# A change to a kernel

A Trainium2 kernel in raw Bass. Each change is traced through the code before it is run; then its result is given, and at the end why.

## The inputs

The reference program's inputs, by name, type and shape:

~~~text
x: float32 [128, 128, 256]
adj: int32 [128, 128, 128]
L0_gnn_weight: float32 [3, 256, 256]
L0_gnn_w_ih: float32 [768, 256]
L0_gnn_w_hh: float32 [768, 256]
L0_gnn_b_ih: float32 [768]
L0_gnn_b_hh: float32 [768]
L1_gnn_W: float32 [256, 256]
L1_gnn_a: float32 [1, 512]
~~~

## The kernel

This version passes the check below. Parts that the changes do not touch are left out, as marked.

~~~python
from contextlib import ExitStack
import concourse.bass as bass
from concourse import mybir
F32 = mybir.dt.float32
F32R = mybir.dt.float32r
F16 = mybir.dt.float16
I32 = mybir.dt.int32
ALU = mybir.AluOpType
ACT = mybir.ActivationFunctionType
AX_X = mybir.AxisListType.X
AX_XY = mybir.AxisListType.XY
AX_XYZ = mybir.AxisListType.XYZ
P = 128
D = 256
KC = D // P
GROUP = 4
T = GROUP * P
LAYERS = 3
GATES = 3 * KC
ALPHA = 0.2
EPS = 1e-5
MASKED = -1e30
HSCALE = 2048.0
NSCALE = 16.0
VSCALE = 16.0
PSCALE = 16384.0
# ... lines 27 to 30 left out
SIDE = {
# ... lines 32 to 72 left out
    (5, 7): [("split_gnn", 1, 1), ("first_transpose", 1, 0, 1), ("first_transpose", 1, 1, 1), ("apply_att", 0, 0)],
    (1, 6): [("scores", 0, -1)],
    (3, 6): [("scores", 1, -1)],
    (4, 1): [("softmax", 1, -1)],
# ... lines 77 to 82 left out
    24: [("neighbours", 0, 0)],
    28: [("neighbours", 0, 1)],
}
HEAD = [("apply_gnn", 1), ("split_gnn", 1), ("first_transpose", 1, 0),
        ("first_transpose", 1, 1)]
# ... lines 88 to 103 stand in the diff
    return p * 4 + 2 * a + c + 1
def per_graph(p, a, b):
    return p * 8 + 4 * a + b + 1
def per_gate(p, a, layer, c):
# ... lines 108 to 113 stand in the diff
    if not (isinstance(count, int) and count < 1):
        engine.wait_ge(semaphore, count)
def graph_blocks(nc, x, adj, weight, w_ih, w_hh, b_ih, b_hh, att_w, att_a, out):
    graphs = x.shape[0]
    pairs = graphs // (2 * GROUP)
    assert x.shape[1:] == (P, D) and weight.shape[0] == LAYERS and graphs == pairs * 2 * GROUP
    ctx = ExitStack()
    with ctx:
        def sb(name, shape, dtype):
            return ctx.enter_context(nc.sbuf_tensor(name, shape, dtype))
        def sem(name):
            return ctx.enter_context(nc.semaphore(name))
        ident = sb("ident", [P, P], F32)
        wi_hi = sb("wi_hi", [P, LAYERS, KC, 3 * D], F16)
# ... lines 128 to 132 left out
        c12 = sb("c12", [P, 2, D], F32)
# ... lines 134 to 140 left out
        down_gate, down_half, down_att = (down[:, i:i + 1] for i in range(3))
        consts = sb("consts", [P, 4, GROUP], F32)
        quarter, per_d, eps, minus_half = (consts[:, i, :] for i in range(4))
        def both(name, shape, dtype):
            return [sb(f"{name}{a}", shape, dtype) for a in range(2)]
# ... lines 146 to 149 left out
        ht = both("ht", [P, KC, T], F32)
# ... lines 151 to 153 left out
        relu_gnn = sb("relu_gnn", [P, GROUP, D], F32)
        def bank(name):
            return ctx.enter_context(nc.psum_tensor(name, [P, 512], F32))
        nb_bank, t_bank = bank("nb_bank"), bank("t_bank")
        KINDS = ("gnn", "att")
        stats = {k: sb(f"stats_{k}", [P, GROUP, 6], F32) for k in KINDS}
        ln_all = {k: sb(f"ln_{k}", [P, 11, GROUP], F32) for k in KINDS}
        ln = {k: [ln_all[k][:, i, :] for i in range(11)] for k in KINDS}
# ... lines 162 to 164 left out
        adj_s_ready, first_h_lo_ready = sem("adj_s_ready"), sem("first_h_lo_ready")
        stats_ready = {k: sem(f"stats_{k}_ready") for k in KINDS}
        ln_step = {k: sem(f"ln_step_{k}") for k in KINDS}
        LN_STEPS = 10
        nb_hi_ready, nb_lo_ready, nb_done, x1_ready = sem("nb_hi_ready"), sem("nb_lo_ready"), sem("nb_done"), sem("x1_ready")
# ... lines 170 to 172 left out
        out_v = out.rearrange("(n b) t d -> n t b d", b=GROUP)
        adj_v = adj.rearrange("(n b) s t -> n s b t", b=GROUP)
        def dram_group(view, index):
            return view[bass.ds(index, 1)].rearrange("n t b d -> (n t) b d")
# ... lines 177 to 219 left out
        def norm_factors(pool, kind, p, a, last_read):
            base = (per_group(p, a) - 1) * LN_STEPS
            st = stats[kind]
            total, gap, m2, gap2, gap2_4, m2_d, var, rstd, scaled, shift, var_eps = ln[kind]
            step = ln_step[kind]
            pool.wait_ge(stats_ready[kind], per_group(p, a))
            wait_reached(pool, last_read, per_group(p, a) - 1)
            nc.gpsimd.tensor_tensor(total, st[:, :, 1], st[:, :, 4], ALU.add).then_inc(step, 1)
            nc.gpsimd.tensor_tensor(gap, st[:, :, 1], st[:, :, 4], ALU.subtract).then_inc(step, 1)
            nc.gpsimd.tensor_tensor(m2, st[:, :, 2], st[:, :, 5], ALU.add).then_inc(step, 1)
            pool.wait_ge(step, base + 2)
            nc.gpsimd.tensor_tensor(scaled, total, minus_half, ALU.mult)
            nc.gpsimd.tensor_tensor(gap2, gap, gap, ALU.mult).then_inc(step, 1)
            pool.wait_ge(step, base + 3)
            nc.gpsimd.tensor_tensor(m2_d, m2, per_d, ALU.mult).then_inc(step, 1)
            pool.wait_ge(step, base + 4)
            nc.gpsimd.tensor_tensor(gap2_4, gap2, quarter, ALU.mult).then_inc(step, 1)
            pool.wait_ge(step, base + 6)
            nc.gpsimd.tensor_tensor(var, gap2_4, m2_d, ALU.add).then_inc(step, 1)
            pool.wait_ge(step, base + 7)
            nc.gpsimd.tensor_tensor(var_eps, var, eps, ALU.add).then_inc(step, 1)
            pool.wait_ge(step, base + 8)
            nc.gpsimd.tensor_tensor(rstd, var_eps, minus_half, ALU.pow).then_inc(step, 1)
            pool.wait_ge(step, base + 9)
            nc.gpsimd.tensor_tensor(shift, scaled, rstd, ALU.mult).then_inc(step, 1)
        def products(bank_ap, terms, start=True, stop=True):
            todo = [m for w_hi, w_lo, d_hi, d_lo in terms for m in ((w_hi, d_hi), (w_hi, d_lo), (w_lo, d_hi))]
            for i, (w, d) in enumerate(todo):
                last = nc.tensor.matmul(bank_ap, w, d, start=start and i == 0,
                                        stop=stop and i == len(todo) - 1)
            return last
# ... lines 251 to 278 left out
        with ExitStack() as setup:
            def tmp(name, shape, dtype=F32):
                return setup.enter_context(nc.sbuf_tensor(name, shape, dtype))
# ... lines 282 to 301 left out
            hi_ready = setup.enter_context(nc.semaphore("hi_ready"))
# ... lines 303 to 340 left out
            with nc.Block() as block:
# ... lines 342 to 432 left out
                def _(dve):
# ... lines 434 to 466 left out
                    def fill(n, *which):
# ... lines 468 to 471 left out
                        hi, lo, scale = split_target(*which)
# ... lines 473 to 494 left out
        x_res = both("x_res", [P, GROUP, D], F32)
        x_out = both("x_out", [P, GROUP, D], F32)
        adj_att = both("adj_att", [P, GROUP, P], I32)
        u_hi = both("u_hi", [P, GROUP, D], F16)
        u_lo = both("u_lo", [P, GROUP, D], F16)
        s12 = both("s12", [P, GROUP, 2], F32)
        row_scale = both("row_scale", [P, GROUP], F32)
        relu_att = sb("relu_att", [P, GROUP, D], F32)
        dot_terms = sb("dot_terms", [P, GROUP, 2, D], F32)
        vt_hi = sb("vt_hi", [P, KC, T], F16)
        vt_lo = sb("vt_lo", [P, KC, T], F16)
        hn_b = [sb(f"hn_b{c}", [P, T], F32) for c in range(2)]
# ... lines 507 to 511 left out
        score = sb("score", [P, GROUP, P], F32)
        prob = sb("prob", [P, GROUP, P], F32)
        prob_s = sb("prob_s", [P, 2, GROUP, P], F16)
        pt_s = sb("pt_s", [P, 2, GROUP, P], F16)
        row_max = sb("row_max", [P, GROUP], F32)
        minus_max = sb("minus_max", [P, GROUP], F32)
        row_sum = sb("row_sum", [P, GROUP], F32)
        row_inv = sb("row_inv", [P, GROUP], F32)
        row_live = sb("row_live", [P, GROUP], F32)
        hn_bank, r_bank, in_bank, z_bank = bank("hn_bank"), bank("r_bank"), bank("in_bank"), bank("z_bank")
# ... lines 522 to 533 stand in the diff
        hn_done, r_done, in_done = sem("hn_done"), sem("r_done"), sem("in_done")
        res_t_done = sem("res_t_done")
        gather_done, s2_done, attend_done = sem("gather_done"), sem("s2_done"), sem("attend_done")
        pt_landed = [sem(f"pt_landed{a}") for a in range(2)]
        hn_ready, tanh_r_ready, n_ready, tanh_z_ready = (sem("hn_ready"), sem("tanh_r_ready"), sem("n_ready"),
                                                         sem("tanh_z_ready"))
        ht_hi_ready = sem("ht_hi_ready")
        relu_att_ready = sem("relu_att_ready")
        u_hi_ready, vt_hi_ready, prob_ready, prob_hi_ready = (sem("u_hi_ready"), sem("vt_hi_ready"),
                                                               sem("prob_ready"), sem("prob_hi_ready"))
        rn_ready, n_pre_ready, diff_ready, zdiff_ready, h_ready = (sem("rn_ready"), sem("n_pre_ready"),
                                                                   sem("diff_ready"), sem("zdiff_ready"),
                                                                   sem("h_ready"))
        ht_lo_ready = sem("ht_lo_ready")
        u_lo_ready, vt_lo_ready, prob_lo_ready = sem("u_lo_ready"), sem("vt_lo_ready"), sem("prob_lo_ready")
        dots_ready = sem("dots_ready")
        mask_ready, sum_ready, leaky_ready, masked_ready, max_ready, minus_max_ready = (
            sem("mask_ready"), sem("sum_ready"), sem("leaky_ready"), sem("masked_ready"), sem("max_ready"),
            sem("minus_max_ready"))
        inv_ready, row_scale_ready, out_ready = sem("inv_ready"), sem("row_scale_ready"), sem("out_ready")
# ... lines 554 to 561 left out
        def all_pairs(engine, gate, side):
# ... lines 563 to 566 left out
            with engine.Fori(1, pairs - 1) as p:
                slots(p, gate, side)
            slots(pairs - 1, gate, side)
            for stage, *which in TAIL:
                if stage in side:
                    side[stage](pairs - 1, *which)
        with nc.Block() as block:
            @block.sync
            def _(sp):
                def store(p, a):
# ... lines 577 to 582 stand in the diff
                    sp.dma_start(x_res[a][:], dram_group(x_v, index)).then_inc(x_res_loaded[a], 16)
                    wait_reached(sp, mask_ready, per_group(p - 1, a))
                    sp.dma_start(adj_att[a][:], dram_group(adj_v, index)).then_inc(adj_att_loaded[a], 16)
                def transpose(p, a, layer, c):
                    sp.wait_ge(ht_lo_ready, per_later_layer(p, a, layer, c))
                    sp.sem_inc(sp_step, 1)
                    sp.dma_start_transpose(h_s[a][:, c].rearrange("p s b t -> p (s b) t"),
                                           ht_s[layer % 2][a][:, c].rearrange("p s t -> p (s t)")).then_inc(
                                               h_landed[layer - 1][a][c], 16)
                def probs_transpose(p, a):
                    sp.wait_ge(prob_lo_ready, per_group(p, a))
                    sp.sem_inc(sp_step, 1)
                    wait_reached(sp, gather_done, per_chunk(p, a, 0) - 1)
                    sp.sem_inc(sp_step, 1)
                    sp.dma_start_transpose(pt_s[:].rearrange("p s b t -> p (s b) t"),
# ... lines 598 to 607 stand in the diff
                    n = per_gate(p, a, layer, c)
                    row = {"hn": 4, "r": 0, "in": 4, "z": 2}[name] + c
                    cols = slice(row * P, (row + 1) * P)
                    from_h = [(wh_hi[:, k, cols], wh_lo[:, k, cols], ht_s[layer % 2][a][:, k, 0, :],
# ... lines 612 to 614 left out
                    if name == "hn":
                        if c == 0 and layer == 0:
                            for k in range(KC):
                                pe.wait_ge(first_ht_landed[a][k], per_load(p))
                        elif c == 0:
                            pe.wait_ge(ht_lo_ready, per_later_layer(p, a, layer, 1))
                        wait_reached(pe, hn_ready, n - 1)
                        products(hn_bank[:], from_h).then_inc(hn_done, 1)
                    elif name == "r":
                        wait_reached(pe, tanh_r_ready, n - 1)
                        products(r_bank[:], from_h, stop=False)
                        if c == 0:
                            pe.wait_ge(nb_lo_ready, per_gate(p, a, layer, 1))
                        products(r_bank[:], from_nb, start=False).then_inc(r_done, 1)
                    elif name == "in":
                        wait_reached(pe, n_pre_ready, n - 1)
                        products(in_bank[:], from_nb).then_inc(in_done, 1)
                    else:
                        wait_reached(pe, tanh_z_ready, n - 1)
                        products(z_bank[:], from_h + from_nb).then_inc(z_done, 1)
                def columns_of(source, b):
# ... lines 636 to 698 stand in the diff
                    n = per_gate(p, a, layer, c)
                    if name == "hn":
                        act.wait_ge(hn_done, n)
                        wait_reached(act, rn_ready, n - 2)
                        nc.scalar.activation(hn_b[c][:], hn_bank[:], ACT.Identity,
                                             bias=b_hn[:, c:c + 1], scale=down_gate).then_inc(hn_ready, 1)
                    elif name == "r":
                        act.wait_ge(r_done, n)
                        wait_reached(act, rn_ready, n - 2)
                        nc.scalar.activation(tanh_r[c][:], r_bank[:], ACT.Tanh, bias=b_rz[:, c:c + 1],
                                             scale=down_half).then_inc(tanh_r_ready, 1)
                    elif name == "z":
                        act.wait_ge(n_pre_ready, n)
                        wait_reached(act, h_ready, n - 2)
                        nc.scalar.activation(n_out[c][:], n_pre[c][:], ACT.Tanh,
                                             bias=bih[:, 4 + c:5 + c]).then_inc(n_ready, 1)
                        act.wait_ge(z_done, n)
                        wait_reached(act, zdiff_ready, n - 2)
                        nc.scalar.activation(tanh_z[c][:], z_bank[:], ACT.Tanh, bias=b_rz[:, 2 + c:3 + c],
                                             scale=down_half).then_inc(tanh_z_ready, 1)
# ... lines 719 to 722 left out
                def apply_att(p, a):
# ... lines 724 to 727 left out
                def split_att(p, a):
                    wait_reached(act, gather_done, per_chunk(p, 0, 0) - 1)
                    act.wait_ge(relu_att_ready, per_group(p, a))
                    nc.scalar.activation(u_hi[a][:], relu_att[:], ACT.Copy, scale=HSCALE).then_inc(u_hi_ready, 1)
                def softmax(p, a):
                    act.wait_ge(minus_max_ready, per_group(p, a))
                    for b in range(GROUP):
                        last = nc.scalar.activation(prob[:, b, :], score[:, b, :], ACT.Exp,
                                                    bias=minus_max[:, b:b + 1], accum_out=row_sum[:, b:b + 1])
                    last.then_inc(prob_ready, 1)
                def split_probs(p, a):
                    act.wait_ge(prob_ready, per_group(p, a))
                    if a == 1:
                        act.wait_ge(pt_landed[0], per_load(p))
# ... lines 742 to 758 stand in the diff
                    n = per_gate(p, a, layer, c)
                    if name == "r":
                        dve.wait_ge(hn_ready, n)
                        dve.wait_ge(tanh_r_ready, n)
                        wait_reached(dve, n_ready, n - 2)
                        nc.vector.scalar_tensor_tensor(n_pre[c][:], tanh_r[c][:], 1.0, hn_b[c][:], ALU.add,
                                                       ALU.mult).then_inc(rn_ready, 1)
                    elif name == "in":
                        dve.wait_ge(rn_ready, n)
                        dve.wait_ge(in_done, n)
                        nc.vector.scalar_tensor_tensor(n_pre[c][:], in_bank[:], down_gate, n_pre[c][:], ALU.mult,
                                                       ALU.add).then_inc(n_pre_ready, 1)
                def update(p, a, layer, c):
                    n = per_gate(p, a, layer, c)
                    dve.wait_ge(n_ready, n)
                    wait_reached(dve, h_ready, n - 2)
                    if layer == 0:
                        dve.wait_ge(ht_ready, per_chunk(p, a, c))
                    nc.vector.scalar_tensor_tensor(diff[c][:], ht[a][:, c, :], 1.0 / HSCALE if layer == 0 else 1.0,
                                                   n_out[c][:], ALU.mult, ALU.subtract).then_inc(diff_ready, 1)
                    dve.wait_ge(diff_ready, n)
                    dve.wait_ge(tanh_z_ready, n)
                    nc.vector.scalar_tensor_tensor(diff[c][:], tanh_z[c][:], 1.0, diff[c][:], ALU.add,
                                                   ALU.mult).then_inc(zdiff_ready, 1)
                    dve.wait_ge(zdiff_ready, n)
                    nc.vector.scalar_tensor_tensor(ht[a][:, c, :], diff[c][:], 0.5, n_out[c][:], ALU.mult,
                                                   ALU.add).then_inc(h_ready, 1)
                def split_state(p, a, layer, c):
                    q = layer % 2
                    dve.wait_ge(ht_hi_ready, per_later_layer(p, a, layer, c))
                    nc.vector.scalar_tensor_tensor(ht_s[q][a][:, c, 1, :], ht[a][:, c, :], HSCALE, ht_s[q][a][:, c, 0, :],
# ... lines 790 to 802 stand in the diff
                    wait_reached(dve, gather_done, per_chunk(p, 0, 0) - 1)
                    nc.vector.scalar_tensor_tensor(u_lo[a][:], relu_att[:], HSCALE, u_hi[a][:], ALU.mult,
                                                   ALU.subtract).then_inc(u_lo_ready, 1)
                def dots(p, a, half):
                    for b in (2 * half, 2 * half + 1):
                        for i in range(2):
                            last = nc.vector.tensor_tensor_reduce(dot_terms[:, b, i, :], relu_att[:, b, :],
                                                                  c12[:, i, :], 1.0, 0.0, ALU.mult, ALU.add,
                                                                  s12[a][:, b, i:i + 1])
                    if half == 1:
                        last.then_inc(dots_ready, 1)
                def scores(p, a):
                    n = per_group(p, a)
                    dve.wait_ge(adj_att_loaded[a], per_load(p))
                    wait_reached(dve, prob_lo_ready, n - 1)
                    nc.vector.tensor_scalar(prob[:], adj_att[a][:], 0.0, MASKED, ALU.is_equal,
# ... lines 819 to 825 stand in the diff
                    nc.vector.scalar_tensor_tensor(score[:], score[:], ALPHA, score[:], ALU.mult,
                                                   ALU.max).then_inc(leaky_ready, 1)
                    dve.wait_ge(leaky_ready, n)
                    dve.wait_ge(mask_ready, n)
                    nc.vector.tensor_tensor(score[:], score[:], prob[:], ALU.add).then_inc(masked_ready, 1)
                    dve.wait_ge(masked_ready, n)
                    nc.vector.tensor_reduce(row_max[:], score[:], AX_X, ALU.max).then_inc(max_ready, 1)
                    dve.wait_ge(max_ready, n)
                    nc.vector.tensor_scalar(minus_max[:], row_max[:], -1.0, None, ALU.mult).then_inc(minus_max_ready, 1)
                def split_probs(p, a):
                    n = per_group(p, a)
                    dve.wait_ge(prob_ready, n)
                    nc.vector.tensor_scalar(row_live[:], row_max[:], 0.5 * MASKED, down_att, ALU.is_gt, ALU.mult)
                    nc.vector.reciprocal(row_inv[:], row_sum[:]).then_inc(inv_ready, 1)
                    dve.wait_ge(inv_ready, n)
                    nc.vector.tensor_tensor(row_scale[a][:], row_live[:], row_inv[:],
                                            ALU.mult).then_inc(row_scale_ready, 1)
# ... lines 843 to 872 stand in the diff
                    pool.wait_ge(first_ht_landed[a][c], per_load(p))
# ... lines 874 to 885 stand in the diff
    import numpy as _np
    import concourse.bacc as _bacc
    from concourse import mybir as _mybir
    from concourse.bass_utils import run_bass_kernel_spmd as _run
# ... lines 890 to 899 left out
~~~

## The check

Each version is built for the chip and then run in the instruction-level simulator with its race detector on. The run must end, and the outputs must be finite and agree with the reference within bounds. A version can fail by a data race, a semaphore race, a deadlock, NaN or inf, wrong values, a read of memory that it has not written, or a refusal by the build. The simulator fills memory that was never written with NaN and refuses most reads of bytes that still belong to an earlier tile.

## Change 1, to the kernel above

~~~diff
--- before.py
+++ after.py
@@ -88,16 +88,22 @@
 LAST_SLOT_SIDE = {
     (5, 0): [("residual", 0, 0, 0), ("update", 0, 2, 1, 0)],
     (5, 1): [("gather", 1, 1, -1), ("attend", 1, 0, -1)],
-    (5, 2): [("residual", 0, 1, 0), ("stats_att", 0, 0)],
+    (5, 2): [("residual", 0, 1, 0), ("stats_att", 0, 0), ("tail_norm", 0, 0)],
     (5, 3): [("attend", 1, 1, -1), ("load_att", 1, 0), ("store", 1, -1)],
-    (5, 4): [("update", 1, 2, 0, 0), ("apply_att", 0, 0)],
-    (5, 5): [("split_att", 0, 0)],
+    (5, 4): [("update", 1, 2, 0, 0), ("tail_apply", 0, 0), ("tail_u_hi", 0, 0), ("tail_dots", 0, 0, 0)],
+    (5, 5): [("tail_mask", 0, 0)],
+    (5, 6): [("tail_dots", 0, 1, 0)],
 }
-TAIL = [("update", 1, 2, 1), ("residual", 1, 0), ("residual", 1, 1), ("stats_att", 1), ("dots", 0, 0),
-        ("dots", 0, 1), ("scores", 0), ("apply_att", 1), ("split_att", 1), ("softmax", 0), ("dots", 1, 0),
-        ("dots", 1, 1), ("split_probs", 0), ("probs_transpose", 0), ("scores", 1), ("gather", 0, 0), ("gather", 0, 1),
-        ("softmax", 1), ("attend", 0, 0), ("split_probs", 1), ("probs_transpose", 1), ("attend", 0, 1), ("store", 0), ("gather", 1, 0),
-        ("gather", 1, 1), ("attend", 1, 0), ("attend", 1, 1), ("store", 1)]
+TAIL = [("update", 1, 2, 1), ("residual", 1, 0), ("tail_row", 0, 0), ("tail_row", 0, 1), ("residual", 1, 1),
+        ("stats_att", 1), ("tail_norm", 1), ("tail_mask", 1), ("tail_apply", 1), ("tail_u_hi", 1),
+        ("tail_scores", 0, 0), ("tail_softmax", 0, 0), ("tail_dots", 1, 0), ("tail_row", 1, 0), ("tail_dots", 1, 1),
+        ("tail_row", 1, 1), ("tail_probs", 0, 0), ("tail_pt_hi", 0, 0), ("tail_scores", 0, 1), ("tail_softmax", 0, 1),
+        ("tail_scores", 1, 0), ("tail_softmax", 1, 0), ("tail_pt_lo", 0, 0), ("tail_probs", 0, 1), ("tail_pt_hi", 0, 1),
+        ("tail_scores", 1, 1), ("tail_softmax", 1, 1), ("tail_u_lo", 0), ("tail_pt_lo", 0, 1), ("tail_probs", 1, 0),
+        ("tail_pt_hi", 1, 0), ("tail_gather", 0, 0), ("tail_pt_lo", 1, 0), ("tail_gather", 0, 1), ("tail_probs", 1, 1),
+        ("tail_pt_hi", 1, 1), ("tail_u_lo", 1), ("tail_scale", 0), ("tail_attend", 0, 0), ("tail_pt_lo", 1, 1),
+        ("tail_attend", 0, 1), ("tail_gather", 1, 0), ("tail_gather", 1, 1), ("tail_scale", 1), ("tail_store", 0, 0),
+        ("tail_store", 0, 1), ("tail_attend", 1, 0), ("tail_attend", 1, 1), ("tail_store", 1, 0), ("tail_store", 1, 1)]
 def per_group(p, a):
     return p * 2 + a + 1
 def per_chunk(p, a, c):
@@ -108,6 +114,8 @@
     return p * 12 + 4 * layer + 2 * a + c + 1
 def per_later_layer(p, a, layer, c):
     return p * 8 + 4 * (layer - 1) + 2 * a + c + 1
+def per_half(a, half):
+    return 2 * a + half + 1
 def per_load(p):
     return p * 16 + 16
 def wait_reached(engine, semaphore, count):
@@ -522,12 +530,30 @@
         w_bank, s_bank = bank("w_bank"), bank("s_bank")
         def after_gates(p):
             return isinstance(p, int) and p == pairs - 1
-        def scores_bank(p, a):
-            return (s_bank, hn_bank)[a] if after_gates(p) else t_bank
-        def gather_bank(p, half):
-            return (s_bank, r_bank if after_gates(p) else w_bank)[half]
-        def attend_bank(p, half):
-            return (z_bank, nb_bank)[half] if after_gates(p) else (s_bank, w_bank)[half]
+        def residual_bank(p, a, c):
+            return in_bank if after_gates(p) and a == 1 and c == 1 else t_bank
+        attention_banks = (s_bank, w_bank)
+        tail_row_banks = (s_bank, hn_bank)
+        tail_prob_banks = (r_bank, t_bank)
+        tail_gather_banks = ((s_bank, w_bank), (hn_bank, in_bank))
+        tail_attend_banks = ((z_bank, nb_bank), (s_bank, w_bank))
+        tail_relu = (relu_att, relu_gnn)
+        tail_score = (score, hn_b[0][:].rearrange("p (b t) -> p b t", b=GROUP))
+        tail_prob = (prob, hn_b[1][:].rearrange("p (b t) -> p b t", b=GROUP))
+        tail_pt = (pt_s, prob_s)
+        tail_max, tail_neg, tail_sum, tail_inv, tail_live = (both(f"tail_{what}", [P, GROUP], F32) for what in
+                                                             ("max", "neg", "sum", "inv", "live"))
+        tail_relu_ready, tail_dots_ready, tail_mask_ready = (sem("tail_relu_ready"), sem("tail_dots_ready"),
+                                                             sem("tail_mask_ready"))
+        tail_norm_step, tail_norm_ready, tail_row_done = (sem("tail_norm_step"), sem("tail_norm_ready"),
+                                                          sem("tail_row_done"))
+        tail_masked_ready, tail_sum_ready, tail_leaky_ready = (sem("tail_masked_ready"), sem("tail_sum_ready"),
+                                                               sem("tail_leaky_ready"))
+        tail_max_ready, tail_neg_ready, tail_prob_ready = (sem("tail_max_ready"), sem("tail_neg_ready"),
+                                                           sem("tail_prob_ready"))
+        tail_var_ready, tail_rstd_ready = sem("tail_var_ready"), sem("tail_rstd_ready")
+        tail_turned, tail_pt_hi_ready, tail_pt_lo_ready, tail_inv_ready = (
+            sem("tail_turned"), sem("tail_pt_hi_ready"), sem("tail_pt_lo_ready"), sem("tail_inv_ready"))
         x_res_loaded = [sem(f"x_res_loaded{a}") for a in range(2)]
         adj_att_loaded = [sem(f"adj_att_loaded{a}") for a in range(2)]
         out_stored = [sem(f"out_stored{a}") for a in range(2)]
@@ -577,6 +603,11 @@
                     index = sp.snap(p * 2 + a)
                     sp.wait_ge(out_ready, per_chunk(p, a, 1))
                     sp.dma_start(dram_group(out_v, index), x_out[a][:]).then_inc(out_stored[a], 16)
+                def tail_store(p, a, half):
+                    sp.wait_ge(out_ready, per_chunk(p, a, half))
+                    graphs = slice(2 * half, 2 * half + 2)
+                    sp.dma_start(dram_group(out_v, 2 * p + a)[:, graphs, :], x_out[a][:, graphs, :]).then_inc(
+                        out_stored[a], 16)
                 def load_att(p, a):
                     index = sp.snap(p * 2 + a)
                     wait_reached(sp, out_ready, per_chunk(p - 1, a, 1))
@@ -598,10 +629,11 @@
                                            prob_s[:].rearrange("p s b t -> p (s b t)")).then_inc(pt_landed[a], 16)
                 all_pairs(sp, lambda *step: None, {
                     "load_gnn": lambda p, a: load_gnn(sp, p, a), "store": store, "load_att": load_att,
+                    "tail_store": tail_store,
                     "probs_transpose": probs_transpose,
                     "transpose": transpose, "first_transpose": lambda *which: first_transpose_sp(sp, *which)})
                 for a in range(2):
-                    sp.wait_ge(out_stored[a], per_load(pairs - 1))
+                    sp.wait_ge(out_stored[a], per_load(pairs - 2) + 32)
             @block.tensor
             def _(pe):
                 def gate(p, a, layer, name, c):
@@ -636,63 +668,91 @@
                     return source[:, b * P:(b + 1) * P]
                 def residual(p, a, c):
                     pe.wait_ge(h_ready, per_gate(p, a, LAYERS - 1, c))
-                    wait_reached(pe, x1_ready, per_chunk(p, a, c) - 1)
+                    if not (after_gates(p) and a == 1 and c == 1):
+                        wait_reached(pe, x1_ready, per_chunk(p, a, c) - 1)
                     if a == 0 and c == 0:
                         wait_reached(pe, sum_ready, per_group(p - 1, 1))
+                    if after_gates(p) and a == 1 and c == 1:
+                        pe.wait_ge(n_pre_ready, per_gate(p, 1, LAYERS - 1, 1))
                     for b in range(GROUP):
-                        last = nc.tensor.transpose(t_bank[:, b * P:(b + 1) * P], ht[a][:, c, b * P:(b + 1) * P], ident[:])
+                        last = nc.tensor.transpose(residual_bank(p, a, c)[:, b * P:(b + 1) * P],
+                                                   ht[a][:, c, b * P:(b + 1) * P], ident[:])
                     last.then_inc(res_t_done, 1)
                 def scores(p, a):
                     pe.wait_ge(dots_ready, per_group(p, a))
-                    if after_gates(p) and a == 1:
-                        pe.wait_ge(hn_ready, per_gate(p, 1, LAYERS - 1, 1))
-                    elif after_gates(p):
-                        pe.wait_ge(out_ready, per_chunk(p - 1, 1, 0))
-                    elif a == 1:
+                    if a == 1:
                         pe.wait_ge(sum_ready, per_group(p, 0))
                     else:
                         pe.wait_ge(x1_ready, per_chunk(p, 1, 1))
                     for b in range(GROUP):
-                        last = nc.tensor.transpose(scores_bank(p, a)[:, b * P:(b + 1) * P],
+                        last = nc.tensor.transpose(t_bank[:, b * P:(b + 1) * P],
                                                    s12[a][:, b, 1:2].broadcast_to([P, P]), ident[:])
                     last.then_inc(s2_done, 1)
-                def gather(p, a, half):
-                    n = per_chunk(p, a, half)
-                    pe.wait_ge(u_lo_ready, per_group(p, a))
-                    pe.wait_ge(pt_landed[a], per_load(p))
-                    if after_gates(p) and half == 1:
-                        pe.wait_ge(tanh_r_ready, per_gate(p, 1, LAYERS - 1, 1))
-                        if a == 1:
-                            pe.wait_ge(vt_lo_ready, n - 2)
-                    elif not after_gates(p):
-                        wait_reached(pe, out_ready, n - 2 + (half == 0))
-                    else:
-                        pe.wait_ge(sum_ready, per_group(p, a))
+                def gather_products(banks, pt, a, half):
                     for k in range(KC):
                         for i in range(2):
                             b = 2 * half + i
-                            target = gather_bank(p, half)[:, (2 * k + i) * P:(2 * k + i + 1) * P]
+                            target = banks[half][:, (2 * k + i) * P:(2 * k + i + 1) * P]
                             cols = slice(k * P, (k + 1) * P)
                             last = products(target, [(u_hi[a][:, b, cols], u_lo[a][:, b, cols],
-                                                      pt_s[:, 0, b, :], pt_s[:, 1, b, :])])
-                    last.then_inc(gather_done, 1)
-                def attend(p, a, half):
-                    n = per_chunk(p, a, half)
-                    pe.wait_ge(vt_lo_ready, n)
-                    if after_gates(p) and a == 0:
-                        pe.wait_ge(tanh_z_ready, per_gate(p, 1, LAYERS - 1, 1))
-                        pe.wait_ge(nb_lo_ready, per_gate(p, 1, LAYERS - 1, 1))
-                    elif after_gates(p):
-                        pe.wait_ge(out_ready, n - 2)
+                                                      pt[:, 0, b, :], pt[:, 1, b, :])])
+                    return last
+                def gather(p, a, half):
+                    pe.wait_ge(u_lo_ready, per_group(p, a))
+                    pe.wait_ge(pt_landed[a], per_load(p))
+                    wait_reached(pe, out_ready, per_chunk(p, a, 0) - 1)
+                    gather_products(attention_banks, pt_s, a, half).then_inc(gather_done, 1)
+                def attend_products(banks, half):
                     for i in range(2):
                         nodes = slice((2 * half + i) * P, (2 * half + i + 1) * P)
-                        last = products(attend_bank(p, half)[:, i * D:(i + 1) * D],
+                        last = products(banks[half][:, i * D:(i + 1) * D],
                                         [(vt_hi[:, k, nodes], vt_lo[:, k, nodes], wa_hi[:, k, :], wa_lo[:, k, :])
                                          for k in range(KC)])
-                    last.then_inc(attend_done, 1)
+                    return last
+                def attend(p, a, half):
+                    pe.wait_ge(vt_lo_ready, per_chunk(p, a, half))
+                    attend_products(attention_banks, half).then_inc(attend_done, 1)
+                def tail_row(p, a, half):
+                    pe.wait_ge(tail_dots_ready, per_half(a, half))
+                    if a == 0:
+                        pe.wait_ge(out_ready, per_chunk(p - 1, 1, 0))
+                    else:
+                        pe.wait_ge(hn_ready, per_gate(p, 1, LAYERS - 1, 1))
+                    for b in (2 * half, 2 * half + 1):
+                        last = nc.tensor.transpose(tail_row_banks[a][:, b * P:(b + 1) * P],
+                                                   s12[a][:, b, 1:2].broadcast_to([P, P]), ident[:])
+                    last.then_inc(tail_row_done, 1)
+                def tail_probs(p, a, half):
+                    pe.wait_ge(tail_prob_ready, per_half(a, half))
+                    if a == 0:
+                        pe.wait_ge(tanh_r_ready, per_gate(p, 1, LAYERS - 1, 1))
+                    else:
+                        pe.wait_ge(x1_ready, per_chunk(p, 1, 0))
+                    for b in (2 * half, 2 * half + 1):
+                        last = nc.tensor.transpose(tail_prob_banks[a][:, b * P:(b + 1) * P], tail_prob[a][:, b, :],
+                                                   ident[:])
+                    last.then_inc(tail_turned, 1)
+                def tail_gather(p, a, half):
+                    pe.wait_ge(u_lo_ready, per_group(p, a))
+                    pe.wait_ge(tail_pt_lo_ready, per_half(a, half))
+                    if half == 0:
+                        pe.wait_ge(tail_sum_ready, per_half(a, 1))
+                    elif a == 0:
+                        pe.wait_ge(out_ready, per_chunk(p - 1, 1, 1))
+                    else:
+                        pe.wait_ge(x1_ready, per_chunk(p, 1, 1))
+                    gather_products(tail_gather_banks[a], tail_pt[a], a, half).then_inc(gather_done, 1)
+                def tail_attend(p, a, half):
+                    pe.wait_ge(vt_lo_ready, per_chunk(p, a, half))
+                    if a == 0 and half == 0:
+                        pe.wait_ge(tanh_z_ready, per_gate(p, 1, LAYERS - 1, 1))
+                    elif a == 0:
+                        pe.wait_ge(nb_lo_ready, per_gate(p, 1, LAYERS - 1, 1))
+                    attend_products(tail_attend_banks[a], half).then_inc(attend_done, 1)
                 all_pairs(pe, gate, {
                     "residual": residual, "neighbours": lambda *which: neighbours_pe(pe, *which), "gather": gather,
-                    "scores": scores, "attend": attend})
+                    "scores": scores, "attend": attend, "tail_row": tail_row, "tail_probs": tail_probs,
+                    "tail_gather": tail_gather, "tail_attend": tail_attend})
             @block.scalar
             def _(act):
                 def gate(p, a, layer, name, c):
@@ -742,17 +802,52 @@
                     else:
                         wait_reached(act, pt_landed[1], per_load(p - 1))
                     nc.scalar.activation(prob_s[:, 0], prob[:], ACT.Copy, scale=PSCALE).then_inc(prob_hi_ready, 1)
-                def gather(p, a, half):
+                def evict_gather(banks, p, a, half):
                     act.wait_ge(gather_done, per_chunk(p, a, half))
                     wait_reached(act, attend_done, per_chunk(p, a, 0) - 1)
                     nc.scalar.activation(vt_hi[:, :, 2 * P * half:2 * P * (half + 1)],
-                                         gather_bank(p, half)[:].rearrange("p (k t) -> p k t", k=KC), ACT.Copy,
+                                         banks[half][:].rearrange("p (k t) -> p k t", k=KC), ACT.Copy,
                                          scale=VSCALE / (HSCALE * PSCALE)).then_inc(vt_hi_ready, 1)
+                def gather(p, a, half):
+                    evict_gather(attention_banks, p, a, half)
+                def tail_gather(p, a, half):
+                    evict_gather(tail_gather_banks[a], p, a, half)
+                def tail_apply(p, a):
+                    act.wait_ge(tail_norm_ready, a + 1)
+                    if a == 0:
+                        act.wait_ge(u_lo_ready, per_group(p, 0) - 1)
+                        act.wait_ge(dots_ready, per_group(p, 0) - 1)
+                    else:
+                        act.wait_ge(first_h_lo_ready, per_group(p, 1))
+                    rstd, shift = ln["att"][7], ln["att"][9]
+                    for b in range(GROUP):
+                        last = nc.scalar.activation(tail_relu[a][:, b, :], x_res[a][:, b, :], ACT.Relu,
+                                                    bias=shift[:, b:b + 1], scale=rstd[:, b:b + 1])
+                        if b % 2 == 1:
+                            last.then_inc(tail_relu_ready, 1)
+                def tail_u_hi(p, a):
+                    act.wait_ge(gather_done, per_chunk(p, 0, 0) - 1)
+                    act.wait_ge(tail_relu_ready, per_half(a, 1))
+                    nc.scalar.activation(u_hi[a][:], tail_relu[a][:], ACT.Copy, scale=HSCALE).then_inc(u_hi_ready, 1)
+                def tail_softmax(p, a, half):
+                    act.wait_ge(tail_neg_ready, per_half(a, half))
+                    for b in (2 * half, 2 * half + 1):
+                        last = nc.scalar.activation(tail_prob[a][:, b, :], tail_score[a][:, b, :], ACT.Exp,
+                                                    bias=tail_neg[a][:, b:b + 1], accum_out=tail_sum[a][:, b:b + 1])
+                    last.then_inc(tail_prob_ready, 1)
+                def tail_pt_hi(p, a, half):
+                    act.wait_ge(tail_turned, per_half(a, half))
+                    act.wait_ge(gather_done, per_chunk(p, 0, 0) - 1)
+                    graphs = slice(2 * half, 2 * half + 2)
+                    nc.scalar.activation(tail_pt[a][:, 0, graphs, :],
+                                         tail_prob_banks[a][:].rearrange("p (b t) -> p b t", b=GROUP)[:, graphs, :],
+                                         ACT.Copy, scale=PSCALE).then_inc(tail_pt_hi_ready, 1)
                 all_pairs(act, gate, {
                     "apply_gnn": lambda p, a: apply_gnn(act, p, a), "apply_att": apply_att, "split_state": split_state,
                     "neighbours": lambda *which: neighbours_act(act, *which), "split_att": split_att,
                     "gather": gather, "softmax": softmax,
-                    "split_probs": split_probs})
+                    "split_probs": split_probs, "tail_gather": tail_gather, "tail_apply": tail_apply,
+                    "tail_u_hi": tail_u_hi, "tail_softmax": tail_softmax, "tail_pt_hi": tail_pt_hi})
             @block.vector
             def _(dve):
                 def gate(p, a, layer, name, c):
@@ -790,13 +885,16 @@
                                                    ALU.mult, ALU.subtract).then_inc(ht_lo_ready, 1)
                 def stats_att(p, a):
                     dve.wait_ge(x1_ready, per_chunk(p, a, 1))
-                    wait_reached(dve, ln_step["att"], (per_group(p, a) - 1) * LN_STEPS)
+                    if after_gates(p) and a == 1:
+                        dve.wait_ge(tail_norm_ready, 1)
+                    else:
+                        wait_reached(dve, ln_step["att"], (per_group(p, a) - 1) * LN_STEPS)
                     statistics("att", x_res[a])
                 def residual(p, a, c):
                     dve.wait_ge(x_res_loaded[a], per_load(p))
                     dve.wait_ge(res_t_done, per_chunk(p, a, c))
                     part = x_res[a][:, :, c * P:(c + 1) * P]
-                    nc.vector.tensor_tensor(part, part, t_bank[:].rearrange("p (b t) -> p b t", b=GROUP),
+                    nc.vector.tensor_tensor(part, part, residual_bank(p, a, c)[:].rearrange("p (b t) -> p b t", b=GROUP),
                                             ALU.add).then_inc(x1_ready, 1)
                 def split_att(p, a):
                     dve.wait_ge(u_hi_ready, per_group(p, a))
@@ -819,7 +917,7 @@
                                             ALU.mult).then_inc(mask_ready, 1)
                     dve.wait_ge(s2_done, n)
                     wait_reached(dve, prob_ready, n - 1)
-                    nc.vector.tensor_tensor(score[:], scores_bank(p, a)[:].rearrange("p (b t) -> p b t", b=GROUP),
+                    nc.vector.tensor_tensor(score[:], t_bank[:].rearrange("p (b t) -> p b t", b=GROUP),
                                             s12[a][:, :, 0:1].broadcast_to([P, GROUP, P]),
                                             ALU.add).then_inc(sum_ready, 1)
                     dve.wait_ge(sum_ready, n)
@@ -843,30 +941,119 @@
                     dve.wait_ge(prob_hi_ready, n)
                     nc.vector.scalar_tensor_tensor(prob_s[:, 1], prob[:], PSCALE, prob_s[:, 0], ALU.mult,
                                                    ALU.subtract).then_inc(prob_lo_ready, 1)
-                def gather(p, a, half):
+                def evict_gather(banks, p, a, half):
                     dve.wait_ge(vt_hi_ready, per_chunk(p, a, half))
                     part = slice(2 * P * half, 2 * P * (half + 1))
                     nc.vector.scalar_tensor_tensor(vt_lo[:, :, part],
-                                                   gather_bank(p, half)[:].rearrange("p (k t) -> p k t", k=KC),
+                                                   banks[half][:].rearrange("p (k t) -> p k t", k=KC),
                                                    VSCALE / (HSCALE * PSCALE), vt_hi[:, :, part],
                                                    ALU.mult, ALU.subtract).then_inc(vt_lo_ready, 1)
-                def attend(p, a, half):
+                def finish(banks, p, a, half):
                     dve.wait_ge(attend_done, per_chunk(p, a, half))
                     dve.wait_ge(row_scale_ready, per_group(p, a))
                     wait_reached(dve, out_stored[a], per_load(p - 1))
                     for i in range(2):
                         b = 2 * half + i
                         last = nc.vector.scalar_tensor_tensor(
-                            x_out[a][:, b, :], attend_bank(p, half)[:, i * D:(i + 1) * D],
+                            x_out[a][:, b, :], banks[half][:, i * D:(i + 1) * D],
                             row_scale[a][:, b:b + 1], x_res[a][:, b, :], ALU.mult, ALU.add)
                     last.then_inc(out_ready, 1)
+                def gather(p, a, half):
+                    evict_gather(attention_banks, p, a, half)
+                def attend(p, a, half):
+                    finish(attention_banks, p, a, half)
+                def tail_gather(p, a, half):
+                    evict_gather(tail_gather_banks[a], p, a, half)
+                def tail_attend(p, a, half):
+                    finish(tail_attend_banks[a], p, a, half)
+                def tail_norm(p, a):
+                    base = 5 * a
+                    st = stats["att"]
+                    total, gap, m2, gap2_4, m2_d, var_eps = (ln["att"][i] for i in (0, 1, 2, 4, 5, 10))
+                    rstd, shift = ln["att"][7], ln["att"][9]
+                    dve.wait_ge(stats_ready["att"], per_group(p, a))
+                    if a == 0:
+                        dve.wait_ge(relu_att_ready, per_group(p, 0) - 1)
+                    else:
+                        dve.wait_ge(tail_relu_ready, per_half(0, 1))
+                    nc.vector.tensor_tensor(gap, st[:, :, 1], st[:, :, 4], ALU.subtract).then_inc(tail_norm_step, 1)
+                    nc.vector.tensor_tensor(m2, st[:, :, 2], st[:, :, 5], ALU.add).then_inc(tail_norm_step, 1)
+                    dve.wait_ge(tail_norm_step, base + 1)
+                    nc.vector.scalar_tensor_tensor(gap2_4, gap, 0.25, gap, ALU.mult, ALU.mult).then_inc(tail_norm_step, 1)
+                    dve.wait_ge(tail_norm_step, base + 2)
+                    nc.vector.tensor_scalar(m2_d, m2, 1.0 / D, EPS, ALU.mult, ALU.add).then_inc(tail_norm_step, 1)
+                    dve.wait_ge(tail_norm_step, base + 4)
+                    nc.vector.tensor_tensor(var_eps, gap2_4, m2_d, ALU.add).then_inc(tail_var_ready, 1)
+                    nc.vector.tensor_tensor(total, st[:, :, 1], st[:, :, 4], ALU.add).then_inc(tail_norm_step, 1)
+                    dve.wait_ge(tail_norm_step, base + 5)
+                    dve.wait_ge(tail_rstd_ready, a + 1)
+                    nc.vector.scalar_tensor_tensor(shift, total, -0.5, rstd, ALU.mult, ALU.mult).then_inc(tail_norm_ready, 1)
+                def tail_dots(p, a, half):
+                    dve.wait_ge(tail_relu_ready, per_half(a, half))
+                    for b in (2 * half, 2 * half + 1):
+                        for i in range(2):
+                            last = nc.vector.tensor_tensor_reduce(dot_terms[:, b, i, :], tail_relu[a][:, b, :],
+                                                                  c12[:, i, :], 1.0, 0.0, ALU.mult, ALU.add,
+                                                                  s12[a][:, b, i:i + 1])
+                    last.then_inc(tail_dots_ready, 1)
+                def tail_mask(p, a):
+                    dve.wait_ge(adj_att_loaded[a], per_load(p))
+                    if a == 0:
+                        dve.wait_ge(prob_lo_ready, per_group(p, 0) - 1)
+                    else:
+                        dve.wait_ge(rn_ready, per_gate(p, 1, LAYERS - 1, 1))
+                    nc.vector.tensor_scalar(tail_prob[a][:], adj_att[a][:], 0.0, MASKED, ALU.is_equal,
+                                            ALU.mult).then_inc(tail_mask_ready, 1)
+                def tail_scores(p, a, half):
+                    n = per_half(a, half)
+                    graphs = slice(2 * half, 2 * half + 2)
+                    mask, e = tail_prob[a][:, graphs, :], tail_score[a][:, graphs, :]
+                    dve.wait_ge(tail_mask_ready, a + 1)
+                    dve.wait_ge(tail_dots_ready, n)
+                    nc.vector.tensor_tensor(mask, mask, s12[a][:, graphs, 0:1].broadcast_to([P, 2, P]),
+                                            ALU.add).then_inc(tail_masked_ready, 1)
+                    dve.wait_ge(tail_masked_ready, n)
+                    dve.wait_ge(tail_row_done, n)
+                    if a == 0:
+                        dve.wait_ge(prob_ready, per_group(p, 0) - 1)
+                    nc.vector.tensor_tensor(e, tail_row_banks[a][:].rearrange("p (b t) -> p b t", b=GROUP)[:, graphs, :],
+                                            mask, ALU.add).then_inc(tail_sum_ready, 1)
+                    dve.wait_ge(tail_sum_ready, n)
+                    nc.vector.scalar_tensor_tensor(e, e, ALPHA, e, ALU.mult, ALU.max).then_inc(tail_leaky_ready, 1)
+                    dve.wait_ge(tail_leaky_ready, n)
+                    nc.vector.tensor_reduce(tail_max[a][:, graphs], e, AX_X, ALU.max).then_inc(tail_max_ready, 1)
+                    dve.wait_ge(tail_max_ready, n)
+                    nc.vector.tensor_scalar(tail_neg[a][:, graphs], tail_max[a][:, graphs], -1.0, None,
+                                            ALU.mult).then_inc(tail_neg_ready, 1)
+                def tail_pt_lo(p, a, half):
+                    graphs = slice(2 * half, 2 * half + 2)
+                    dve.wait_ge(tail_pt_hi_ready, per_half(a, half))
+                    nc.vector.scalar_tensor_tensor(
+                        tail_pt[a][:, 1, graphs, :],
+                        tail_prob_banks[a][:].rearrange("p (b t) -> p b t", b=GROUP)[:, graphs, :], PSCALE,
+                        tail_pt[a][:, 0, graphs, :], ALU.mult, ALU.subtract).then_inc(tail_pt_lo_ready, 1)
+                def tail_u_lo(p, a):
+                    dve.wait_ge(u_hi_ready, per_group(p, a))
+                    nc.vector.scalar_tensor_tensor(u_lo[a][:], tail_relu[a][:], HSCALE, u_hi[a][:], ALU.mult,
+                                                   ALU.subtract).then_inc(u_lo_ready, 1)
+                def tail_scale(p, a):
+                    dve.wait_ge(tail_prob_ready, per_half(a, 1))
+                    nc.vector.tensor_scalar(tail_live[a][:], tail_max[a][:], 0.5 * ALPHA * MASKED, down_att, ALU.is_gt,
+                                            ALU.mult)
+                    nc.vector.reciprocal(tail_inv[a][:], tail_sum[a][:]).then_inc(tail_inv_ready, 1)
+                    dve.wait_ge(tail_inv_ready, a + 1)
+                    nc.vector.tensor_tensor(row_scale[a][:], tail_live[a][:], tail_inv[a][:],
+                                            ALU.mult).then_inc(row_scale_ready, 1)
                 all_pairs(dve, gate, {
                     "stats_gnn": lambda p, a: stats_gnn(dve, p, a), "split_gnn": lambda p, a: split_gnn(dve, p, a),
                     "stats_att": stats_att,
                     "update": update, "split_state": split_state,
                     "residual": residual, "split_att": split_att, "dots": dots,
                     "neighbours": lambda *which: neighbours_dve(dve, *which), "gather": gather, "scores": scores,
-                    "split_probs": split_probs, "attend": attend})
+                    "split_probs": split_probs, "attend": attend, "tail_norm": tail_norm, "tail_dots": tail_dots,
+                    "tail_mask": tail_mask, "tail_scores": tail_scores, "tail_pt_lo": tail_pt_lo,
+                    "tail_u_lo": tail_u_lo, "tail_scale": tail_scale, "tail_gather": tail_gather,
+                    "tail_attend": tail_attend})
             @block.gpsimd
             def _(pool):
                 def whole_state(p, a, c):
@@ -874,12 +1061,16 @@
                     wait_reached(pool, res_t_done, per_chunk(p - 1, a, c))
                     nc.gpsimd.tensor_tensor(ht[a][:, c, :], ht_s[0][a][:, c, 0, :], ht_s[0][a][:, c, 1, :],
                                             ALU.add).then_inc(ht_ready, 1)
+                def tail_norm(p, a):
+                    pool.wait_ge(tail_var_ready, a + 1)
+                    nc.gpsimd.tensor_tensor(ln["att"][7], ln["att"][10], minus_half, ALU.pow).then_inc(tail_rstd_ready, 1)
                 whole_state(0, 0, 0)
                 whole_state(0, 0, 1)
                 all_pairs(pool, lambda *step: None, {
                     "first_transpose": whole_state,
                     "stats_gnn": lambda p, a: norm_factors(pool, "gnn", p, a, relu_gnn_ready),
-                    "stats_att": lambda p, a: norm_factors(pool, "att", p, a, relu_att_ready)})
+                    "stats_att": lambda p, a: after_gates(p) or norm_factors(pool, "att", p, a, relu_att_ready),
+                    "tail_norm": tail_norm})
 _INS = ["x", "adj", "L0_gnn_weight", "L0_gnn_w_ih", "L0_gnn_w_hh", "L0_gnn_b_ih", "L0_gnn_b_hh", "L1_gnn_W",
         "L1_gnn_a"]
 def kernel(**inputs):
~~~

### Trace

1. The diff in order.
 - Schedules: the last slot and TAIL are rewritten with `tail_*` stages.
 - `per_half(a, half)` gives counts 1 to 4.
 - Banks and buffers: new bank tuples; `tail_score[1]` and `tail_prob[1]` alias `hn_b`; `tail_pt[1]` is `prob_s`; ten `[P, GROUP]` tensors; new semaphores.
 - SP: `tail_store`; the final wait becomes `per_load(pairs - 2) + 32`.
 - PE: `residual` (1,1) goes to in_bank; `tail_row`, `tail_probs`, `tail_gather`, `tail_attend` are new.
 - ACT: gather eviction, `tail_apply`, `tail_u_hi`, `tail_softmax`, `tail_pt_hi`.
 - DVE: `tail_norm`, dots, mask, scores, pt_lo, u_lo, scale.
 - Pool: one pow per group.

2. Do steady-state gathers keep their waits? The old count was `n - 2 + (half == 0)`. With c = per_chunk(p,a,0), half 0 gives c-1 and half 1 gives c+1-2 = c-1. The new `per_chunk(p, a, 0) - 1` is the same. `attend` keeps its vt_lo wait.

3. Store counts. The main part leaves 16(pairs-1) on `out_stored[a]`, and two tail halves add 32. The final wait is 16(pairs-1)+32, the full sum, so the order of the halves does not matter. DVE `finish` waits for 16(pairs-1), which it has already seen before half 0 can be stored. The halves of `x_out` are disjoint bytes.

4. Normalization. `tail_norm_step` receives gap, m2, gap2_4, m2_d, total: five per group, matching `base = 5 * a`. var_eps waits base+4; Pool's pow waits `tail_var_ready`; shift waits base+5 and `tail_rstd_ready`. For a=1, `stats_att` waits `tail_norm_ready` 1 before it overwrites stats, and `tail_norm` waits `tail_relu_ready` 2 before rstd and shift change. Pool's operands are all SBUF. This closes.

5. Are the aliased buffers free? hn_b is last read by the DVE "r" gate; `tail_mask(1)` waits `rn_ready` at the last gate, and scores(1,*) follow on DVE. relu_att is guarded by u_lo and dots counts, relu_gnn by `first_h_lo_ready`. pt_s and prob_s are written after `gather_done` at `per_chunk(p, 0, 0) - 1`; that gather itself waited for both pt_landed transfers. These accesses are ordered.

6. Values. The mask is now added before leaky, so a masked score is about -2e29. The threshold `0.5 * ALPHA * MASKED` is -1e29, so a fully masked row has scale 0 and a mixed row drops its masked terms as exp underflows. The fp32 PE transpose of `tail_prob` gives the layout the DMA transpose gave, and the hi/lo split with PSCALE is unchanged.

7. Deadlock? PE runs row00, row01, residual11, row10, row11, probs00, probs01, probs10, gather00, gather01, probs11, attend00, attend01, gather10. ACT runs softmax00, pt_hi00, softmax01, softmax10, pt_hi01, softmax11, pt_hi10, gather00, gather01, pt_hi11. DVE runs scores00, dots10, dots11, scores01, scores10, pt_lo00, scores11, u_lo0, pt_lo01, gather00, pt_lo10, gather01. Each wait points to something earlier: gather00 needs pt_lo count 1 and sum count 2, and pt_hi00 needs probs00, behind row11, which needs dots11, issued after scores00 whose inputs exist. No cycle appears.

8. Bank reuse between stages. in_bank: `residual` waits `n_pre_ready` at the last gate, and gather11 waits x1_ready for chunk (1,1). t_bank: `tail_probs(1,*)` waits x1_ready for (1,0). r_bank waits tanh_r_ready. hn_bank: rows wait hn_ready, gather10 waits sum count 4. s_bank: gather00 waits sum count 2. z_bank and nb_bank have their waits. Whole-stage handovers close.

9. Two halves inside one bank, which the old tail filled in one stage. Can PE write half 1 while DVE reads half 0? For row(0,*), scores00 follows DVE `residual(1,1)`, which waits res_t_done from a PE transpose after row01. The Trainium skill's TensorE page says matmuls complete in program order, so s_bank is safe.

10. For hn_bank, scores10 has n=3: `dve.wait_ge(tail_row_done, n)` passes once row10 is done. row11 writes columns 256 to 511 of the same bank and raises the count to 4. No DVE wait before scores10's read needs row11: scores01 asks only for row count 2. The pair stays unordered, whatever its usual timing.

11. For r_bank, probs00 writes columns 0 to 255. DVE pt_lo00 reads them after `tail_pt_hi_ready` 1, behind scores01 and scores10. PE probs01 writes columns 256 to 511 after `pe.wait_ge(tail_prob_ready, 2)`. That comes from ACT softmax01, which follows pt_hi00, so ACT's read is ordered. Nothing in the chain waits for `tail_pt_lo_ready` 1, so PE may write r_bank during DVE's read. ACT pt_hi01 and DVE pt_lo00 may also read it together.

12. t_bank repeats it for DVE's read: probs11 waits prob count 4 and sits behind gather01, which needs pt_lo count 2; pt_lo10 is count 3. The Trainium skill's PSUM page says any two engines on one bank and quadrant at once collide, disjoint columns and read-with-read included, so disjoint halves give no protection.

13. Space and semaphores: ten tensors of 16 bytes per partition and about twenty semaphores; both growths are small.

14. Weighing: counts, values, aliases and queue order close. What remains is unordered same-bank access in steps 10 to 12, with no byte overlap. The forecast is a race report on a bank, r_bank or hn_bank first. The doubt is whether the detector works by bank or by byte, and whether timing separates the pairs.

Verdict before the run: it fails with a data race (chance of passing: 46 in 100).

### Result

The version failed with a data race.

~~~text
PsumBankConflict: PSUM bank conflict (core 0): DVE READ(hn_bank) and the earlier PE WRITE(hn_bank) both use PSUM bank 2, partitions 0-31, and nothing orders them: the earlier instruction is PE instruction #10392 and engine DVE is only synchronized with PE instructions through #10390.
Prior Instruction I-3082 :  PE Matmult out=[dt.float32@hn_bank_set+384:[[512, 128], [1, 128]]] in=[dt.float32@ident_set:[[128, 128], [1, 128]], dt.float32@s121_set+7:[[8, 128], [0, 128]]] start_tensor_calc=True stop_tensor_calc=True is_transpose=True tile_size=(128, 128) tile_position=(0, 0)  update:S[tail_row_done]++1
Current Instruction I-5232 : DVE TensorTensor wait:S[tail_row_done]>=3 out=[dt.float32@hn_b0_set:[[512, 128], [1, 256]]] in=[dt.float32@hn_bank_set:[[512, 128], [1, 256]], dt.float32@hn_b1_set:[[512, 128], [1, 256]]] op=AluOpType.add  update:S[tail_sum_ready]++1
~~~

## Trying a fix

Step 10 found it: I-3082, PE #10392, is `tail_row(1, 1)` writing `hn_bank` from column 384, and I-5232 is `tail_scores(1, 0)`, which waited only for `tail_row_done` 3, so DVE was synchronized through #10390. Steps 11 and 12 name the like slips in `r_bank` and `t_bank`.

~~~diff
--- before.py
+++ after.py
@@ -725,4 +725,6 @@
                 def tail_probs(p, a, half):
                     pe.wait_ge(tail_prob_ready, per_half(a, half))
+                    if half == 1:
+                        pe.wait_ge(tail_pt_lo_ready, per_half(a, 0))
                     if a == 0:
                         pe.wait_ge(tanh_r_ready, per_gate(p, 1, LAYERS - 1, 1))
@@ -1014,5 +1016,5 @@
                                             ALU.add).then_inc(tail_masked_ready, 1)
                     dve.wait_ge(tail_masked_ready, n)
-                    dve.wait_ge(tail_row_done, n)
+                    dve.wait_ge(tail_row_done, per_half(a, 1))
                     if a == 0:
                         dve.wait_ge(prob_ready, per_group(p, 0) - 1)
~~~

Waiting for row counts 2 and 4 puts both row halves before the first score read. `tail_probs(a, 1)` waiting for `tail_pt_lo_ready` 1 or 3 follows DVE's read, and ACT's next read follows through `tail_turned`. No cycle appears: `tail_dots(1, 1)` precedes `tail_scores(1, 0)` on DVE, and neither `tail_pt_lo(a, 0)` needs the second probs stage. No space is added. A later tail fault, hidden until now, is the main risk. Chance of passing: 86 in 100.

The patched version passed the check.

The run confirms that the patched version passes; it was not run on a chip. The patch cures the fault. `tail_scores(1, 0)` gives up reading `hn_bank` before `tail_row(1, 1)` ends; for a=0 that order already held. `tail_probs(a, 1)` gives up overlapping `tail_pt_lo(a, 0)`. The half stages remain. No run tested the added PE wait alone, but the printed code leaves the accesses of steps 11 and 12 unordered without it.

## Why change 1 failed

The rule comes from the message and the Trainium skill's PSUM page: two engines in one bank and quadrant need an order, even on disjoint columns. The old tail wrote all four blocks before one `s2_done` increment, which DVE awaited.

A chip can be harmed: the skill page reports `PSUM_COLLISION` and wrong reads for a TensorE write overlapping a VectorE read. The code permits the overlap; whether it occurs in time is not run.

The trace in hindsight. The forecast was right. Step 10 decided it. Step 5 is false in "that gather itself waited for both pt_landed transfers": the gather behind `per_chunk(p, 0, 0) - 1` is (p-1, 1, 1), which waits only `pt_landed[1]`; `pt_landed[0]` was awaited by an earlier gather on the same PE queue. The conclusion there stands. The result settles step 14's doubt whether the detector works by bank or by byte: it goes by bank, and it demands an order. The second fault, of steps 11 and 12 on r_bank and t_bank, was not reported by any run; the patched version orders those accesses.

To carry over. When a stage that filled one PSUM bank is split into halves, check that each access by one engine is ordered, before or after, against every access by another engine to the same bank and 32-partition quadrant, two reads included, since disjoint columns do not separate two engines.
